# Reordering the per-group softmax-max, score, exp and output-transpose pipeline of the attention phase across the PE, ACT, DVE and SP queues

A Trainium2 kernel in raw Bass, reviewed for correctness before it was run.

## The reference

~~~python
import numpy as np
import jax
import jax.numpy as jnp
def _softmax(x, axis=-1):
    return jax.nn.softmax(x, axis=axis)
def _gelu(x):
    return jax.nn.gelu(x, approximate=True)
def _silu(x):
    return jax.nn.silu(x)
def _sigmoid(x):
    return jax.nn.sigmoid(x)
def _layernorm(x, axis=-1, eps=1e-05):
    m = jnp.mean(x, axis=axis, keepdims=True)
    v = jnp.var(x, axis=axis, keepdims=True)
    return (x - m) / jnp.sqrt(v + eps)
def _scatter_add(tgt, idx, src, axis=0):
    return tgt.at[idx].add(src)
def _segment_sum(src, seg, n):
    return jax.ops.segment_sum(src, seg, n)
kernel_name = 'mk_lm_tower_d1_tok_ids1024_r4_1a863f'
def setup_inputs(seed: int=0):
    np.random.seed(seed)
    _w = jnp.asarray
    def _rec_inputs():
        import jax
        import jax.numpy as jnp
        _rk = jax.random.key(seed)
        x = jax.random.randint(jax.random.fold_in(_rk, 1), (4, 512), 0, 256, jnp.int32)
        return x
    x = _rec_inputs()
    def _L0_tok_setup():
        import jax, jax.numpy as jnp
        import numpy as np
        B, T, V = (8, 512, 256)
        key = jax.random.key(seed)
        k1, k2, k3, k4, k5 = jax.random.split(key, 5)
        idx = jax.random.randint(k1, (B, T), 0, V)
        v = 0.02 * jax.random.normal(k2, (T, 1), dtype=jnp.float32)
        Wk = 0.02 * jax.random.normal(k3, (V, V), dtype=jnp.float32)
        Wq = 0.02 * jax.random.normal(k4, (V, V), dtype=jnp.float32)
        Wv = 0.02 * jax.random.normal(k5, (V, V), dtype=jnp.float32)
        return {'idx': idx, 'v': v, 'Wk': Wk, 'Wq': Wq, 'Wv': Wv}
    _L0_tok_all = _L0_tok_setup()
    _L0_tok_in = {k: v for k, v in _L0_tok_all.items() if k in ('v', 'Wk', 'Wq', 'Wv')}
    del _L0_tok_all
    def _L0_attn_setup():
        import jax, jax.numpy as jnp
        import numpy as np
        EMBED = 256
        HEADS = 16
        HEAD_DIM = EMBED // HEADS
        key = jax.random.key(seed)
        k1, k2, k3, k4, k5 = jax.random.split(key, 5)
        scale = 1.0 / np.sqrt(EMBED)
        return {'x': jax.random.normal(k1, (4, 512, EMBED), dtype=jnp.float32), 'qkv_w': jax.random.uniform(k2, (3 * EMBED, EMBED), minval=-scale, maxval=scale, dtype=jnp.float32), 'qkv_b': jax.random.uniform(k3, (3 * EMBED,), minval=-scale, maxval=scale, dtype=jnp.float32), 'out_w': jax.random.uniform(k4, (EMBED, EMBED), minval=-scale, maxval=scale, dtype=jnp.float32), 'out_b': jax.random.uniform(k5, (EMBED,), minval=-scale, maxval=scale, dtype=jnp.float32)}
    _L0_attn_all = _L0_attn_setup()
    _L0_attn_in = {k: v for k, v in _L0_attn_all.items() if k in ('qkv_w', 'qkv_b', 'out_w', 'out_b')}
    del _L0_attn_all
    def _L0_ffn_setup():
        import jax, jax.numpy as jnp
        import numpy as np
        LORA_DIM = 16
        LORA_TOKEN_INDEX = 1
        B, S, D, H = (4, 512, 256, 1024)
        key = jax.random.key(seed)
        ks = jax.random.split(key, 6)
        x = jax.random.normal(ks[0], (B, S, D), dtype=jnp.float32)
        W1 = jax.random.normal(ks[1], (H, D), dtype=jnp.float32) * 0.02
        b1 = jnp.zeros((H,), dtype=jnp.float32)
        W2 = jax.random.normal(ks[2], (D, H), dtype=jnp.float32) * 0.02
        b2 = jnp.zeros((D,), dtype=jnp.float32)
        scale = jnp.asarray(0.001, dtype=jnp.float32)
        return {'x': x, 'W1': W1, 'b1': b1, 'W2': W2, 'b2': b2, 'scale': scale}
    _L0_ffn_all = _L0_ffn_setup()
    _L0_ffn_in = {k: v for k, v in _L0_ffn_all.items() if k in ('W1', 'b1', 'W2', 'b2', 'scale')}
    del _L0_ffn_all
    return {'x': x, 'L0_tok_v': _L0_tok_in['v'], 'L0_tok_Wk': _L0_tok_in['Wk'], 'L0_tok_Wq': _L0_tok_in['Wq'], 'L0_tok_Wv': _L0_tok_in['Wv'], 'L0_attn_qkv_w': _L0_attn_in['qkv_w'], 'L0_attn_qkv_b': _L0_attn_in['qkv_b'], 'L0_attn_out_w': _L0_attn_in['out_w'], 'L0_attn_out_b': _L0_attn_in['out_b'], 'L0_ffn_W1': _L0_ffn_in['W1'], 'L0_ffn_b1': _L0_ffn_in['b1'], 'L0_ffn_W2': _L0_ffn_in['W2'], 'L0_ffn_b2': _L0_ffn_in['b2'], 'L0_ffn_scale': _L0_ffn_in['scale']}
def reference(x, L0_tok_v, L0_tok_Wk, L0_tok_Wq, L0_tok_Wv, L0_attn_qkv_w, L0_attn_qkv_b, L0_attn_out_w, L0_attn_out_b, L0_ffn_W1, L0_ffn_b1, L0_ffn_W2, L0_ffn_b2, L0_ffn_scale):
    import jax
    import jax.numpy as jnp
    def _L0_tok_ref(idx, v, Wk, Wq, Wv):
        import jax, jax.numpy as jnp
        import numpy as np
        B, T, V = (8, 512, 256)
        Tn = v.shape[0]
        Vn = Wk.shape[0]
        e = jax.nn.one_hot(idx, Vn, dtype=jnp.float32)
        pos = jnp.arange(Tn)
        rel = jnp.clip(pos[:, None] - pos[None, :], 0)
        pos_embd = jnp.tril(v[rel, 0])
        layer_one = jnp.einsum('ts,bsv->btv', pos_embd, e)
        K = layer_one @ Wk.T
        Q = e @ Wq.T
        attention = jnp.einsum('btv,bsv->bts', Q, K)
        causal = jnp.tril(jnp.ones((Tn, Tn), dtype=bool))
        masked_attention = jnp.where(causal, attention, 0.0)
        output = jnp.einsum('bts,bsv->btv', masked_attention, e @ Wv.T)
        logits = output + 0.001
        return logits
    def _L0_attn_ref(x, qkv_w, qkv_b, out_w, out_b):
        import jax, jax.numpy as jnp
        import numpy as np
        EMBED = 256
        HEADS = 16
        HEAD_DIM = EMBED // HEADS
        b, n, _ = x.shape
        qkv = (jnp.einsum('bne,fe->bnf', x, qkv_w) + qkv_b).reshape(b, n, 3, HEADS, HEAD_DIM)
        q, k, v = (qkv[:, :, 0], qkv[:, :, 1], qkv[:, :, 2])
        scores = jnp.einsum('bnhd,bmhd->bhnm', q, k) / jnp.sqrt(jnp.float32(HEAD_DIM))
        attn = jax.nn.softmax(scores, axis=-1)
        out = jnp.einsum('bhnm,bmhd->bnhd', attn, v).reshape(b, n, EMBED)
        return jnp.einsum('bne,fe->bnf', out, out_w) + out_b
    def _L0_ffn_ref(x, W1, b1, W2, b2, scale):
        import jax, jax.numpy as jnp
        import numpy as np
        LORA_DIM = 16
        LORA_TOKEN_INDEX = 1
        B, S, D, H = (4, 512, 256, 1024)
        Bx, Sx, Dx = x.shape
        Hx = W1.shape[0]
        lt = jax.lax.dynamic_slice_in_dim(x, LORA_TOKEN_INDEX, LORA_DIM, axis=1)
        even = lt[:, ::2, :]
        odd = lt[:, 1::2, :]
        m1 = (even[:, :4, :, None] * odd[:, :4, None, :]).reshape(Bx, Hx, Dx)
        m2 = (even[:, 4:, :, None] * odd[:, 4:, None, :]).reshape(Bx, Dx, Hx)
        h = jnp.einsum('bsd,hd->bsh', x, W1) + scale * jnp.einsum('bsd,bhd->bsh', x, m1) + b1
        h = jax.nn.gelu(h, approximate=False)
        out = jnp.einsum('bsh,oh->bso', h, W2) + scale * jnp.einsum('bsh,boh->bso', h, m2) + b2
        return out
    h = _L0_tok_ref(x, L0_tok_v, L0_tok_Wk, L0_tok_Wq, L0_tok_Wv)
    h = h + _L0_attn_ref(_layernorm(h, axis=-1), L0_attn_qkv_w, L0_attn_qkv_b, L0_attn_out_w, L0_attn_out_b)
    h = h + _L0_ffn_ref(_layernorm(h, axis=-1), L0_ffn_W1, L0_ffn_b1, L0_ffn_W2, L0_ffn_b2, L0_ffn_scale)
    return h
_drawn_inputs = setup_inputs
def setup_inputs(seed=0):
    import zlib
    import numpy as np
    out = dict(_drawn_inputs(seed))
    spreads = {'L0_ffn_b1': (0.0, 0.1), 'L0_ffn_b2': (0.0, 0.1)}
    factors = {}
    for name, (base, spread) in spreads.items():
        noise = np.random.default_rng([zlib.crc32(name.encode()), seed]).standard_normal(out[name].shape)
        drawn = base * np.exp(spread * noise) if base else spread * noise
        out[name] = jnp.asarray(drawn.astype(out[name].dtype))
    for name, factor in factors.items():
        out[name] = (out[name] * factor).astype(out[name].dtype)
    return out
~~~

## The kernel before

This version deadlocked:

~~~text
DeadlockException: Deadlock detected!
simulate(): machine quiescent with 9 timeline(s) still parked — deadlock:
  core 0 I-121: parked on SemWait { wait: SyncWait { sync_type: semaphore, id: 146, ant_name: Some("scoresT"), wait_mode: sem_ge_reg, wait_value: None, wait_reg: Some("SP_tmp_118") }, receive_overhead_ns: 0 }
  core 0 I-1585: parked on SemWait { wait: SyncWait { sync_type: semaphore, id: 152, ant_name: Some("att_out"), wait_mode: sem_ge_reg, wait_value: None, wait_reg: Some("PE_tmp_1214") }, receive_overhead_ns: 12 }
  core 0 I-214: parked on SemWait { wait: SyncWait { sync_type: semaphore, id: 129, ant_name: Some("eps_added"), wait_mode: sem_ge_reg, wait_value: None, wait_reg: Some("Pool_tmp_211") }, receive_overhead_ns: 35 }
  core 0 I-216: parked on DeviceAcquire { device: Engine { engine: Pool, component: WAIT_STAGE }, role: OTHER, parts: DeviceParts { mask: 65535, mode: 0 } }
  core 0 I-352: parked on SemWait { wait: SyncWait { sync_type: semaphore, id: 146, ant_name: Some("scoresT"), wait_mode: sem_ge_reg, wait_value: None, wait_reg: Some("Activation_tmp_349") }, receive_overhead_ns: 8 }
  core 0 I-354: parked on DeviceAcquire { device: Engine { engine: Activation, component: WAIT_STAGE }, role: OTHER, parts: DeviceParts { mask: 65535, mode: 0 } }
  core 0 I-356: parked on DeviceAcquire { device: Engine { engine: Activation, component: WAIT_STAGE }, role: OTHER, parts: DeviceParts { mask: 65535, mode: 0 } }
[cut]
~~~

~~~python
from contextlib import ExitStack
import numpy as np
import concourse.bass as bass
from concourse import mybir
F32 = mybir.dt.float32
F32R = mybir.dt.float32r
I32 = mybir.dt.int32
ALU = mybir.AluOpType
ACT = mybir.ActivationFunctionType
AX = mybir.AxisListType
P = 128
B, T = 4, 512
D = 256
HID = 1024
HEADS, HD = 16, 16
NT = T // P
ND = D // P
NH = HID // P
GH = 4
NG = HEADS // GH
GR = GH * HD
VW = 32
MAXROW = 96
STK = MAXROW + 2
EPS = 1e-5
RING = 3
def tower_kernel(nc, A):
    ctx = ExitStack()
    with ctx:
        def sb(name, shape, dt=F32):
            return ctx.enter_context(nc.sbuf_tensor(name, shape, dt))
        def sem(name):
            return ctx.enter_context(nc.semaphore(name))
        ident = sb("ident", [P, P])
        causal = sb("causal", [P, P])
        iota_free = sb("iota_free", [P, D])
        row_id = sb("row_id", [P, ND])
        select = sb("select", [P, 8, P])
        minus_half = sb("minus_half", [P, NT])
        toep = [sb(f"toep_{c}", [P, T], F32R) for c in "hl"]
        g_mat = [sb(f"g_mat_{c}", [P, ND, D], F32R) for c in "hl"]
        wvT = [sb(f"wvT_{c}", [P, ND, D], F32R) for c in "hl"]
        wqkvT = [sb(f"wqkvT_{c}", [P, ND, 3 * D], F32R) for c in "hl"]
        woT = [sb(f"woT_{c}", [P, ND, D], F32R) for c in "hl"]
        w1T = sb("w1T", [P, ND, HID])
        w2T = sb("w2T", [P, NH, D])
        qk_bias = sb("qk_bias", [P, 4])
        v_bias = sb("v_bias", [P, D])
        out_bias = sb("out_bias", [P, D])
        b1_col = sb("b1_col", [P, NH])
        b2_row = sb("b2_row", [P, D])
        scale = sb("scale", [P, 1])
        idx_row = sb("idx_row", [P, B * T], I32)
        idx_col_i = sb("idx_col_i", [P, B * NT], I32)
        idx_col = sb("idx_col", [P, B * NT])
        onehot = sb("onehot", [P, NT, D], F32R)
        onehotT = sb("onehotT", [P, ND, T], F32R)
        pool_a = sb("pool_a", [P, 8704], F32R)
        h = sb("h", [P, NT, D])
        xn = sb("xn", [P, NT, D])
        xT = [sb(f"xT_{c}", [P, ND, T], F32R) for c in "hl"]
        stats = sb("stats", [P, NT, 6])
        mean_var = sb("mean_var", [P, NT, 2])
        var_eps = sb("var_eps", [P, NT])
        rstd = sb("rstd", [P, NT])
        k_stack = sb("k_stack", [P, 2, GH * T], F32R)
        q_stack = sb("q_stack", [P, 2, GH * T], F32R)
        v_ext = sb("v_ext", [P, NT, HEADS, VW])
        probs = sb("probs", [P, 8192])
        row_max = sb("row_max", [P, 2, GH * NT])
        neg_max = [sb(f"neg_max_{c}", [GH * NT, 2, P], F32R) for c in "hl"]
        attT = sb("attT", [P, T])
        inv_sum = sb("inv_sum", [P, NT, GH])
        odd_scaled = sb("odd_scaled", [P, ND, 8])
        hidT = [sb(f"hidT_{c}", [P, RING, T], F32R) for c in "hl"]
        def cut(at, *shape):
            n = int(np.prod(shape))
            names = " ".join(f"d{i}" for i in range(len(shape)))
            sizes = {f"d{i}": s for i, s in enumerate(shape[1:], 1)}
            v = pool_a[:, at:at + n]
            return v if len(shape) == 1 else v.rearrange(f"p ({names}) -> p {names}", **sizes)
        mixT = [cut(0, ND, T), cut(1024, ND, T)]
        qgT = [cut(2048, ND, T), cut(3072, ND, T)]
        ev = cut(4096, NT, 2, D)
        tri = [k * T - P * (k * (k - 1) // 2) for k in range(NT)]
        att = [cut(6144, 1280), cut(6144 + 1280, 1280)]
        qk = [cut(0, 4, T), cut(2048, 4, T)]
        w1_now = [cut(0, ND, HID), cut(2048, ND, HID)]
        w2_now = [cut(4096, NH, D), cut(6144, NH, D)]
        probs_ring = probs[:, :].rearrange("p (u h m n) -> p u h m n", u=2, h=GH, m=2)
        w1_full = probs[:, 0:2048].rearrange("p (j n) -> p j n", j=ND)
        w2_full = probs[:, 2048:4096].rearrange("p (k n) -> p k n", k=NH)
        gelu = probs[:, 4096:8192].rearrange("p (k n) -> p k n", k=NH)
        wstage = probs[:, :]
        def pb(name, shape):
            return ctx.enter_context(nc.psum_tensor(name, shape, F32))
        pair = [pb("pair0", [P, 2, T]), pb("pair1", [P, 2, T])]
        duo = pb("duo", [P, 2, T])
        solo = [pb("solo0", [P, T]), pb("solo1", [P, T])]
        bank = [pair[0][:, 0, :], pair[0][:, 1, :], pair[1][:, 0, :], pair[1][:, 1, :],
                duo[:, 0, :], duo[:, 1, :], solo[0][:, :], solo[1][:, :]]
        loaded = sem("loaded")
        w_loaded = [sem(f"w_loaded{i}") for i in range(4)]
        consts = sem("consts")
        split_h, split_l = sem("split_h"), sem("split_l")
        g_made, g_split_h = sem("g_made"), sem("g_split_h")
        v_set, stacks_set = sem("v_set"), sem("stacks_set")
        idx_ready = sem("idx_ready")
        S = {n: sem(n) for n in (
            "onehot_made", "qg_sum", "mix_sum", "ev_sum", "qg_h", "qg_l", "mix_h", "mix_l", "ev_act", "ev_dve",
            "att_sum", "att_masked", "att_h", "att_l", "tok_sum", "h_made",
            "eps_added", "rstd_made", "xn_made", "turned", "xT_h", "xT_l", "odd_made",
            "qk_sum", "qk_h", "qk_l", "v_sum", "v_made",
            "scores", "reduced", "max_turned", "max_h", "max_l",
            "scoresT", "exped", "pv_done", "attT_made", "att_turned", "recip", "att_out",
            "bias_added", "proj_sum", "resid", "b2_added", "bcast",
            "w1_made", "w1_h", "w1_l", "w2_made", "w2_h", "w2_l",
            "hid_sum", "gelu_made", "hid_h", "hid_l", "hid_used", "out_made")}
        stack_in = [sem("stack_in0"), sem("stack_in1")]
        max_in = [sem("max_in0"), sem("max_in1")]
        h_free = sem("h_free")
        def seq_waits(eng, b, count):
            def wait(name, k):
                eng.wait_ge(S[name], b * count[name] + k)
            return wait
        COUNT = dict(
            onehot_made=6, qg_sum=4, mix_sum=2, ev_sum=4, qg_h=2, qg_l=2, mix_h=2, mix_l=2, ev_act=2, ev_dve=2,
            att_sum=4, att_masked=4, att_h=4, att_l=4, tok_sum=4, h_made=4,
            eps_added=2, rstd_made=2, xn_made=8, turned=6, xT_h=6, xT_l=6, odd_made=2,
            qk_sum=4, qk_h=4, qk_l=4, v_sum=2, v_made=4,
            scores=64, reduced=64, max_turned=4, max_h=4, max_l=4,
            scoresT=32, exped=32, pv_done=8, attT_made=4, att_turned=4, recip=4, att_out=4,
            bias_added=4, proj_sum=4, resid=4, b2_added=4, bcast=4,
            w1_made=4, w1_h=4, w1_l=4, w2_made=2, w2_h=2, w2_l=2,
            hid_sum=8, gelu_made=8, hid_h=8, hid_l=8, hid_used=8, out_made=4)
        def f32(ap):
            return ap.bitcast(F32)
        SPLITS = [(toep, 0, T, 0), (wvT, T, ND * D, 0), (wqkvT, 1024, ND * 3 * D, 1), (woT, 2560, ND * D, 1)]
        def flat(t):
            v = t[:]
            return v if len(v.shape) == 2 else v.rearrange("p a b -> p (a b)")
        block = ctx.enter_context(nc.Block())
        @block.sync
        def _(sp):
            sp.dma_start(wstage[:, 3072:3584].rearrange("p (k n) -> p k n", k=ND),
                         A["wq"].rearrange("(k p) n -> p k n", p=P)).then_inc(w_loaded[2], 16)
            sp.dma_start(wstage[:, 3584:4096].rearrange("p (k n) -> p k n", k=ND),
                         A["wk"].rearrange("(k p) n -> p k n", p=P)).then_inc(w_loaded[2], 16)
            sp.dma_start(wstage[:, 0:T], bass.AP(A["v_pad"].tensor, 0, [[1, P], [1, T]])).then_inc(w_loaded[0], 16)
            sp.dma_start(wstage[:, T:1024].rearrange("p (k n) -> p k n", k=ND),
                         A["wvT"].rearrange("(k p) n -> p k n", p=P)).then_inc(w_loaded[0], 16)
            sp.dma_start(idx_col_i[:, :], A["idx_cols"]).then_inc(loaded, 16)
            sp.dma_start(idx_row[:, :], A["idx"].partition_broadcast(P)).then_inc(loaded, 16)
            sp.dma_start(wstage[:, 1024:2560].rearrange("p (k n) -> p k n", k=ND),
                         A["wqkvT"].rearrange("(k p) n -> p k n", p=P)).then_inc(w_loaded[1], 16)
            sp.dma_start(wstage[:, 2560:3072].rearrange("p (k n) -> p k n", k=ND),
                         A["woT"].rearrange("(k p) n -> p k n", p=P)).then_inc(w_loaded[1], 16)
            sp.dma_start(qk_bias[:, :], A["qk_bias"]).then_inc(loaded, 16)
            sp.dma_start(v_bias[:, :], A["v_bias"].partition_broadcast(P)).then_inc(loaded, 16)
            sp.dma_start(out_bias[:, :], A["out_bias"].partition_broadcast(P)).then_inc(loaded, 16)
            sp.dma_start(b1_col[:, :], A["b1_col"]).then_inc(loaded, 16)
            sp.dma_start(b2_row[:, :], A["b2"].partition_broadcast(P)).then_inc(loaded, 16)
            sp.dma_start(scale[:, :], A["scale"].partition_broadcast(P)).then_inc(loaded, 16)
            sp.dma_start(w1T[:, :, :], A["w1T"].rearrange("(k p) n -> p k n", p=P)).then_inc(loaded, 16)
            sp.dma_start(w2T[:, :, :], A["w2T"].rearrange("(k p) n -> p k n", p=P)).then_inc(loaded, 16)
            sp.sem_inc(h_free, 1)
            sp.wait_ge(stacks_set, 1)
            with sp.Fori(0, B) as b:
                wait = seq_waits(sp, b, COUNT)
                def stack(g):
                    fb, at = g // 2, GR * (g % 2)
                    for dst, f, parts in ((k_stack, 2 + fb, (0, 1, 0)), (q_stack, fb, (0, 0, 1))):
                        for slot, part in enumerate(parts):
                            sp.dma_start(f32(dst[HD * slot:HD * (slot + 1), g % 2, :]),
                                         f32(qk[part][at:at + GR, f, :])).then_inc(stack_in[g % 2], 16)
                def stack_max(g):
                    wait("max_h", g + 1)
                    wait("max_l", g + 1)
                    for part in range(2):
                        sp.dma_start(f32(q_stack[MAXROW + part:MAXROW + part + 1, g % 2, :]),
                                     f32(neg_max[part][:, g % 2, :])).then_inc(max_in[g % 2], 16)
                wait("qk_h", 2)
                wait("qk_l", 2)
                stack(0)
                stack(1)
                stack_max(0)
                wait("qk_h", 4)
                wait("qk_l", 4)
                wait("scoresT", 8)
                stack(2)
                stack_max(1)
                wait("scoresT", 16)
                stack(3)
                stack_max(2)
                stack_max(3)
                for i in range(NT):
                    wait("out_made", i + 1)
                    sp.dma_start(A["out"][b, P * i:P * (i + 1), :], h[:, i, :]).then_inc(h_free, 16)
            sp.wait_ge(h_free, 64 * B + 1)
        @block.gpsimd
        def _(pool):
            pool.memset(ident[:, :], 0.0).then_inc(consts, 1)
            pool.memset(causal[:, :], 1.0).then_inc(consts, 1)
            pool.memset(select[:, :, :], 0.0).then_inc(consts, 1)
            pool.memset(minus_half[:, :], -0.5).then_inc(consts, 1)
            pool.iota(iota_free[:, :], [[1, D]], base=0, channel_multiplier=0,
                      allow_small_or_imprecise_dtypes=True).then_inc(consts, 1)
            pool.iota(row_id[:, :], [[P, ND]], base=0, channel_multiplier=1,
                      allow_small_or_imprecise_dtypes=True).then_inc(consts, 1)
            pool.wait_ge(consts, 6)
            pool.affine_select(out=ident[:, :], in_=ident[:, :], compare_op=ALU.not_equal, fill=1.0,
                               base=0, pattern=[[-1, P]], channel_multiplier=1).then_inc(consts, 1)
            pool.affine_select(out=causal[:, :], in_=causal[:, :], compare_op=ALU.is_ge, fill=0.0,
                               base=0, pattern=[[1, P]], channel_multiplier=-1).then_inc(consts, 1)
            pool.affine_select(out=select[:, :, :], in_=select[:, :, :], compare_op=ALU.not_equal, fill=1.0,
                               base=-1, pattern=[[-2, 8], [0, P]], channel_multiplier=1).then_inc(consts, 1)
            for n, (dst, at, width, load) in enumerate(SPLITS):
                pool.wait_ge(w_loaded[load], 32)
                pool.tensor_scalar(flat(dst[0]), wstage[:, at:at + width], 1.0, 0.0, ALU.mult, ALU.add)\
                    .then_inc(split_h, 1)
            pool.memset(v_ext[:, :, :, HD:VW], 0.0).then_inc(v_set, 1)
            pool.wait_ge(v_set, 1)
            pool.memset(v_ext[:, :, :, HD:HD + 1], 1.0).then_inc(v_set, 1)
            with pool.Fori(0, B) as b:
                wait = seq_waits(pool, b, COUNT)
                def inverse_std(n):
                    wait("eps_added", n + 1)
                    pool.tensor_tensor(rstd[:, :], var_eps[:, :], minus_half[:, :], ALU.pow)\
                        .then_inc(S["rstd_made"], 1)
                inverse_std(0)
                wait("xn_made", NT)
                for i in range(NT):
                    pool.tensor_tensor(h[:, i, :], h[:, i, :], out_bias[:, :], ALU.add)\
                        .then_inc(S["bias_added"], 1)
                inverse_std(1)
                wait("xn_made", 2 * NT)
                for i in range(NT):
                    pool.tensor_tensor(h[:, i, :], h[:, i, :], b2_row[:, :], ALU.add)\
                        .then_inc(S["b2_added"], 1)
        @block.scalar
        def _(act):
            for j in range(ND):
                act.wait_ge(g_made, j + 1)
                act.activation(g_mat[0][:, j, :], bank[j][:, 0:D], ACT.Copy).then_inc(g_split_h, 1)
            with act.Fori(0, B) as b:
                wait = seq_waits(act, b, COUNT)
                def turned_high(n):
                    for j in range(ND):
                        wait("turned", ND * n + j + 1)
                        act.activation(xT[0][:, j, :], bank[(2, 4, 2)[n] + j], ACT.Copy).then_inc(S["xT_h"], 1)
                for j in range(ND):
                    wait("qg_sum", 2 * j + 1)
                    act.activation(qgT[0][:, j, :], bank[2 * j], ACT.Copy).then_inc(S["qg_h"], 1)
                for j in range(ND):
                    wait("mix_sum", j + 1)
                    act.activation(mixT[0][:, j, :], bank[4 + j], ACT.Copy).then_inc(S["mix_h"], 1)
                for n, i in enumerate((0, 2)):
                    wait("ev_sum", i + 1)
                    act.activation(ev[:, i, :, :], bank[(6, 7, 0, 1)[i]], ACT.Copy).then_inc(S["ev_act"], 1)
                for k in range(NT):
                    wait("att_masked", k + 1)
                    act.activation(att[0][:, tri[k]:tri[k] + T - P * k], bank[2 + k][:, P * k:T], ACT.Copy)\
                        .then_inc(S["att_h"], 1)
                act.wait_ge(h_free, b * 64 + 1)
                for i in range(NT):
                    wait("tok_sum", i + 1)
                    act.activation(h[:, i, :], bank[(6, 7, 0, 1)[i]][:, 0:D], ACT.Copy, bias=0.001)\
                        .then_inc(S["h_made"], 1)
                turned_high(0)
                for n, f in enumerate((2, 0, 3, 1)):
                    wait("qk_sum", n + 1)
                    act.activation(qk[0][:, f, :], bank[(0, 1, 6, 7)[n]], ACT.Identity, bias=qk_bias[:, f:f + 1])\
                        .then_inc(S["qk_h"], 1)
                def max_high(g):
                    wait("max_turned", g + 1)
                    act.activation(neg_max[0][:, g % 2, :], bank[7][0:GH * NT, 0:P], ACT.Copy, scale=-1.0)\
                        .then_inc(S["max_h"], 1)
                max_high(0)
                for g in range(NG):
                    for half in range(2):
                        u = 2 * g + half
                        for i in range(GH):
                            n = GH * u + i
                            wait("scoresT", n + 1)
                            if u >= 2 and i == 0:
                                wait("pv_done", u - 1)
                            act.activation(probs_ring[:, u % 2, i, :, :], pair[n % 2][:, :, :], ACT.Exp,
                                           scale=float(HD) ** -0.5).then_inc(S["exped"], 1)
                            if half == 0 and i == 1 and g + 1 < NG:
                                max_high(g + 1)
                            if half == 0 and i == 3 and g >= 1:
                                wait("pv_done", 2 * g)
                                act.activation(attT[:, :], bank[6], ACT.Copy).then_inc(S["attT_made"], 1)
                wait("pv_done", 2 * NG)
                act.activation(attT[:, :], bank[6], ACT.Copy).then_inc(S["attT_made"], 1)
                turned_high(1)
                turned_high(2)
                for i in range(4):
                    wait("w1_made", i + 1)
                    cols = slice(D * i, D * (i + 1))
                    act.activation(w1_now[0][:, :, cols], w1_full[:, :, cols], ACT.Copy).then_inc(S["w1_h"], 1)
                for j in range(ND):
                    wait("w2_made", j + 1)
                    act.activation(w2_now[0][:, j::ND, :], w2_full[:, j::ND, :], ACT.Copy).then_inc(S["w2_h"], 1)
                def hidden_high(k):
                    if k >= RING:
                        wait("hid_used", k - RING + 1)
                    act.wait_ge(S["gelu_made"], b * NH + k + 1)
                    act.activation(hidT[0][:, k % RING, :], gelu[:, k, :], ACT.Copy).then_inc(S["hid_h"], 1)
                for k in range(NH):
                    wait("hid_sum", k + 1)
                    act.activation(gelu[:, k, :], bank[2 + k % 4], ACT.Gelu, bias=b1_col[:, k:k + 1])\
                        .then_inc(S["gelu_made"], 1)
                    if k:
                        hidden_high(k - 1)
                hidden_high(NH - 1)
        @block.vector
        def _(dve):
            for t in (k_stack, q_stack):
                dve.memset(f32(t[32:64, :, :]), 0.0)
                dve.memset(f32(t[64:96, :, :]), 0.0)
            dve.memset(f32(k_stack[MAXROW:STK, :, :]), 1.0).then_inc(stacks_set, 1)
            dve.wait_ge(loaded, 16 * 10)
            dve.tensor_copy(idx_col[:, :], idx_col_i[:, :]).then_inc(idx_ready, 1)
            for n, (dst, at, width, load) in enumerate(SPLITS):
                dve.wait_ge(split_h, n + 1)
                dve.tensor_tensor(flat(dst[1]), wstage[:, at:at + width], f32(flat(dst[0])), ALU.subtract)\
                    .then_inc(split_l, 1)
            for j in range(ND):
                dve.wait_ge(g_split_h, j + 1)
                dve.tensor_tensor(g_mat[1][:, j, :], bank[j][:, 0:D], f32(g_mat[0][:, j, :]), ALU.subtract)\
                    .then_inc(split_l, 1)
            dve.wait_ge(idx_ready, 1)
            dve.wait_ge(consts, 9)
            with dve.Fori(0, B) as b:
                wait = seq_waits(dve, b, COUNT)
                def norm(n):
                    for i in range(NT):
                        wait("resid" if n else "h_made", i + 1)
                        dve.bn_stats(stats[:, i, :], h[:, i, :])
                    dve.drain()
                    for i in range(NT):
                        dve.bn_aggr(mean_var[:, i, :], stats[:, i, :])
                    dve.drain()
                    dve.tensor_scalar(var_eps[:, :], mean_var[:, :, 1], EPS, None, ALU.add)\
                        .then_inc(S["eps_added"], 1)
                    wait("rstd_made", n + 1)
                    for i in range(NT):
                        dve.tensor_scalar(xn[:, i, :], h[:, i, :], mean_var[:, i, 0:1], rstd[:, i:i + 1],
                                          ALU.subtract, ALU.mult).then_inc(S["xn_made"], 1)
                def turned_low(n):
                    for j in range(ND):
                        wait("xT_h", ND * n + j + 1)
                        dve.tensor_tensor(xT[1][:, j, :], bank[(2, 4, 2)[n] + j], f32(xT[0][:, j, :]),
                                          ALU.subtract).then_inc(S["xT_l"], 1)
                for k in range(ND):
                    dve.tensor_scalar(onehotT[:, k, :], idx_row[:, bass.ds(b * T, T)], row_id[:, k:k + 1], None,
                                      ALU.is_equal).then_inc(S["onehot_made"], 1)
                for i in range(NT):
                    dve.tensor_scalar(onehot[:, i, :], iota_free[:, :], idx_col[:, bass.ds(b * NT + i, 1)], None,
                                      ALU.is_equal).then_inc(S["onehot_made"], 1)
                for j in range(ND):
                    wait("qg_sum", 2 * j + 2)
                    dve.tensor_copy(qgT[1][:, j, :], bank[2 * j + 1]).then_inc(S["qg_l"], 1)
                for j in range(ND):
                    wait("mix_h", j + 1)
                    dve.tensor_tensor(mixT[1][:, j, :], bank[4 + j], f32(mixT[0][:, j, :]), ALU.subtract)\
                        .then_inc(S["mix_l"], 1)
                for n, i in enumerate((1, 3)):
                    wait("ev_sum", i + 1)
                    dve.tensor_copy(ev[:, i, :, :], bank[(6, 7, 0, 1)[i]]).then_inc(S["ev_dve"], 1)
                def att_low(k):
                    wait("att_h", k + 1)
                    cols = slice(tri[k], tri[k] + T - P * k)
                    dve.tensor_tensor(att[1][:, cols], bank[2 + k][:, P * k:T], f32(att[0][:, cols]),
                                      ALU.subtract).then_inc(S["att_l"], 1)
                for k in range(NT):
                    wait("att_sum", k + 1)
                    diag = bank[2 + k][:, P * k:P * (k + 1)]
                    dve.tensor_tensor(diag, diag, causal[:, :], ALU.mult).then_inc(S["att_masked"], 1)
                    if k:
                        att_low(k - 1)
                att_low(NT - 1)
                norm(0)
                turned_low(0)
                for n, f in enumerate((2, 0, 3, 1)):
                    wait("qk_h", n + 1)
                    dve.scalar_tensor_tensor(out=qk[1][:, f, :], in0=bank[(0, 1, 6, 7)[n]],
                                             scalar=qk_bias[:, f:f + 1], in1=f32(qk[0][:, f, :]),
                                             op0=ALU.add, op1=ALU.subtract).then_inc(S["qk_l"], 1)
                for i in range(NT):
                    wait("v_sum", i // 2 + 1)
                    dve.tensor_tensor(
                        v_ext[:, i, :, 0:HD],
                        bank[4 + i // 2][:, D * (i % 2):D * (i % 2 + 1)].rearrange("p (h d) -> p h d", d=HD),
                        v_bias[:, :].rearrange("p (h d) -> p h d", d=HD), ALU.add).then_inc(S["v_made"], 1)
                def max_of(n):
                    g = n // (GH * NT)
                    at = n % (GH * NT)
                    wait("scores", n + 1)
                    dve.reduce_max(row_max[:, g % 2, at:at + 1], bank[4 + n % 2], axis=AX.X)\
                        .then_inc(S["reduced"], 1)
                def max_low(g):
                    wait("max_h", g + 1)
                    dve.scalar_tensor_tensor(out=neg_max[1][:, g % 2, :], in0=bank[7][0:GH * NT, 0:P], scalar=-1.0,
                                             in1=f32(neg_max[0][:, g % 2, :]), op0=ALU.mult, op1=ALU.subtract)\
                        .then_inc(S["max_l"], 1)
                def normalise(g):
                    wait("att_turned", g + 1)
                    o = bank[7].rearrange("p (n h w) -> p n h w", n=NT, h=GH)
                    dve.reciprocal(inv_sum[:, :, :], o[:, :, :, HD]).then_inc(S["recip"], 1)
                    wait("recip", g + 1)
                    dve.tensor_tensor(
                        xn[:, :, GR * g:GR * (g + 1)].rearrange("p n (h d) -> p n h d", h=GH), o[:, :, :, 0:HD],
                        inv_sum[:, :, :].unsqueeze(3).broadcast_to([P, NT, GH, HD]), ALU.mult)\
                        .then_inc(S["att_out"], 1)
                def w1_low(i):
                    wait("w1_h", i + 1)
                    cols = slice(D * i, D * (i + 1))
                    dve.tensor_tensor(w1_now[1][:, :, cols], w1_full[:, :, cols], f32(w1_now[0][:, :, cols]),
                                      ALU.subtract).then_inc(S["w1_l"], 1)
                MG = GH * NT
                for n in range(MG):
                    max_of(n)
                max_low(0)
                for n in range(MG, 2 * MG):
                    max_of(n)
                for g in range(NG):
                    if g + 1 < NG:
                        max_low(g + 1)
                    if g + 2 < NG:
                        for n in range(MG):
                            max_of(MG * (g + 2) + n)
                            if n == MG // 2 + 1 and g >= 1:
                                normalise(g - 1)
                    elif g >= 1:
                        normalise(g - 1)
                normalise(NG - 1)
                turned_low(1)
                for i in range(NT):
                    wait("bias_added", i + 1)
                    wait("proj_sum", i + 1)
                    dve.tensor_tensor(h[:, i, :], bank[i][:, 0:D], h[:, i, :], ALU.add).then_inc(S["resid"], 1)
                norm(1)
                turned_low(2)
                for j in range(ND):
                    dve.tensor_scalar(odd_scaled[:, j, :], bank[2 + j][:, 2:18:2], scale[:, 0:1], None, ALU.mult)\
                        .then_inc(S["odd_made"], 1)
                wait("odd_made", ND)
                for i in range(4):
                    wait("bcast", i // 2 + 1)
                    for j in range(ND):
                        last = dve.scalar_tensor_tensor(
                            out=w1_full[:, j, D * i:D * (i + 1)], in0=bank[6 + i // 2][:, D * (i % 2):D * (i % 2 + 1)],
                            scalar=odd_scaled[:, j, i:i + 1], in1=w1T[:, j, D * i:D * (i + 1)],
                            op0=ALU.mult, op1=ALU.add)
                    last.then_inc(S["w1_made"], 1)
                    if i:
                        w1_low(i - 1)
                w1_low(3)
                for j in range(ND):
                    for i in range(4):
                        wait("bcast", 2 + i // 2 + 1)
                        last = dve.scalar_tensor_tensor(
                            out=w2_full[:, j::ND, 64 * i:64 * (i + 1)],
                            in0=bank[i // 2][:, D * (i % 2):D * (i % 2 + 1)].rearrange("p (q r) -> p r q", r=4),
                            scalar=odd_scaled[:, j, 4 + i:5 + i], in1=w2T[:, j::ND, 64 * i:64 * (i + 1)],
                            op0=ALU.mult, op1=ALU.add)
                    last.then_inc(S["w2_made"], 1)
                for j in range(ND):
                    wait("w2_h", j + 1)
                    dve.tensor_tensor(w2_now[1][:, j::ND, :], w2_full[:, j::ND, :], f32(w2_now[0][:, j::ND, :]),
                                      ALU.subtract).then_inc(S["w2_l"], 1)
                for k in range(NH):
                    wait("hid_h", k + 1)
                    if k >= RING:
                        wait("hid_used", k - RING + 1)
                    dve.tensor_tensor(hidT[1][:, k % RING, :], gelu[:, k, :], f32(hidT[0][:, k % RING, :]),
                                      ALU.subtract).then_inc(S["hid_l"], 1)
                for i in range(NT):
                    wait("b2_added", i + 1)
                    wait("hid_used", NH)
                    dve.tensor_tensor(h[:, i, :], bank[(0, 1, 6, 7)[i]][:, 0:D], h[:, i, :], ALU.add)\
                        .then_inc(S["out_made"], 1)
        @block.tensor
        def _(pe):
            def split_product(out, lhs, rhs, inner):
                passes = [(k, a, c) for k in range(inner) for a, c in ((0, 0), (0, 1), (1, 0))]
                for n, (k, a, c) in enumerate(passes):
                    last = pe.matmul(out, lhs(a, k), rhs(c, k), start=(n == 0), stop=(n == len(passes) - 1))
                return last
            wq = wstage[:, 3072:3584].rearrange("p (k n) -> p k n", k=ND)
            wk = wstage[:, 3584:4096].rearrange("p (k n) -> p k n", k=ND)
            pe.wait_ge(w_loaded[2], 32)
            for j in range(ND):
                for k in range(ND):
                    last = pe.matmul(bank[j][:, 0:D], wq[:, k, P * j:P * (j + 1)], wk[:, k, :],
                                     start=(k == 0), stop=(k == ND - 1))
                last.then_inc(g_made, 1)
            pe.wait_ge(split_l, len(SPLITS) + ND)
            pe.wait_ge(consts, 9)
            pe.wait_ge(v_set, 2)
            with pe.Fori(0, B) as b:
                wait = seq_waits(pe, b, COUNT)
                wait("onehot_made", 2)
                for j in range(ND):
                    for part in range(2):
                        for k in range(ND):
                            last = pe.matmul(bank[2 * j + part], g_mat[part][:, k, P * j:P * (j + 1)],
                                             onehotT[:, k, :], start=(k == 0), stop=(k == ND - 1))
                        last.then_inc(S["qg_sum"], 1)
                wait("onehot_made", 6)
                for j in range(ND):
                    for part in range(2):
                        for k in range(NT):
                            last = pe.matmul(bank[4 + j][:, P * k:T], onehot[:, k, P * j:P * (j + 1)],
                                             toep[part][:, 0:T - P * k], start=(part == 0 and k == 0),
                                             stop=(part == 1 and k == NT - 1))
                    last.then_inc(S["mix_sum"], 1)
                for i in range(NT):
                    if i == 2:
                        wait("qg_h", 1)
                    if i == 3:
                        wait("qg_l", 1)
                    for part in range(2):
                        for k in range(ND):
                            last = pe.matmul(bank[(6, 7, 0, 1)[i]][:, D * part:D * (part + 1)],
                                             onehotT[:, k, P * i:P * (i + 1)], wvT[part][:, k, :],
                                             start=(k == 0), stop=(k == ND - 1))
                    last.then_inc(S["ev_sum"], 1)
                wait("qg_h", 2)
                wait("qg_l", 2)
                wait("mix_h", 2)
                wait("mix_l", 2)
                for k in range(NT):
                    split_product(bank[2 + k][:, P * k:T], lambda a, j: mixT[a][:, j, P * k:P * (k + 1)],
                                  lambda c, j: qgT[c][:, j, P * k:T], ND).then_inc(S["att_sum"], 1)
                wait("ev_act", 2)
                wait("ev_dve", 2)
                for i in range(NT):
                    wait("att_h", i + 1)
                    wait("att_l", i + 1)
                    split_product(bank[(6, 7, 0, 1)[i]][:, 0:D],
                                  lambda a, k: att[a][:, tri[k] + P * (i - k):tri[k] + P * (i - k + 1)],
                                  lambda c, k: ev[:, k, c, :], i + 1).then_inc(S["tok_sum"], 1)
                def turn(n):
                    for j in range(ND):
                        for i in range(NT):
                            last = pe.transpose(bank[(2, 4, 2)[n] + j][:, P * i:P * (i + 1)],
                                                xn[:, i, P * j:P * (j + 1)], ident[:, :])
                        last.then_inc(S["turned"], 1)
                wait("xn_made", NT)
                turn(0)
                wait("xT_h", ND)
                wait("xT_l", ND)
                for n, f in enumerate((2, 0, 3, 1)):
                    split_product(bank[(0, 1, 6, 7)[n]], lambda a, k: wqkvT[a][:, k, P * f:P * (f + 1)],
                                  lambda c, k: xT[c][:, k, :], ND).then_inc(S["qk_sum"], 1)
                for i in range(NT):
                    last = split_product(bank[4 + i // 2][:, D * (i % 2):D * (i % 2 + 1)],
                                         lambda a, k: xT[a][:, k, P * i:P * (i + 1)],
                                         lambda c, k: wqkvT[c][:, k, 2 * D:3 * D], ND)
                    if i % 2:
                        last.then_inc(S["v_sum"], 1)
                def scores_for_max(n):
                    g, hd, i = n // (GH * NT), n // NT % GH, n % NT
                    if n < 2:
                        wait("v_made", 2 * n + 2)
                    else:
                        wait("reduced", n - 1)
                    if n % (GH * NT) == 0:
                        pe.wait_ge(stack_in[g % 2], b * 192 + 96 * (g // 2 + 1))
                    at = T * hd
                    pe.matmul(bank[4 + n % 2], q_stack[0:80, g % 2, at + P * i:at + P * (i + 1)],
                              k_stack[0:80, g % 2, at:at + T], start=True, stop=True).then_inc(S["scores"], 1)
                def turn_max(g):
                    wait("reduced", GH * NT * (g + 1))
                    if g == 0:
                        wait("qk_h", 4)
                        wait("qk_l", 4)
                    else:
                        if g >= 2:
                            wait("att_out", g - 1)
                        wait("max_l", g)
                    pe.transpose(bank[7][0:GH * NT, 0:P], row_max[:, g % 2, :], ident[:, :])\
                        .then_inc(S["max_turned"], 1)
                def scoresT_pair(u, i):
                    g, half, n = u // 2, u % 2, GH * u + i
                    if half == 0 and i == 0:
                        pe.wait_ge(max_in[g % 2], b * 64 + 32 * (g // 2 + 1))
                    if n >= 2:
                        wait("exped", n - 1)
                    for m in range(2):
                        at = T * i + P * (2 * half + m)
                        last = pe.matmul(pair[n % 2][:, m, :], k_stack[0:STK, g % 2, at:at + P],
                                         q_stack[0:STK, g % 2, T * i:T * (i + 1)], start=True, stop=True)
                    last.then_inc(S["scoresT"], 1)
                def weigh_values(u, m):
                    g, half = u // 2, u % 2
                    if m == 0:
                        wait("exped", GH * (u + 1))
                        if half == 0 and g >= 1:
                            wait("attT_made", g)
                    for i in range(GH):
                        last = pe.matmul(bank[6][VW * i:VW * (i + 1), :], v_ext[:, 2 * half + m, GH * g + i, :],
                                         probs_ring[:, u % 2, i, m, :], start=(half == 0 and m == 0),
                                         stop=(half == 1 and m == 1))
                    if m == 1:
                        last.then_inc(S["pv_done"], 1)
                def turn_out(g):
                    wait("attT_made", g + 1)
                    if g + 1 < NG:
                        wait("max_l", min(g + 2, NG))
                    for i in range(NT):
                        last = pe.transpose(bank[7][:, P * i:P * (i + 1)], attT[:, P * i:P * (i + 1)], ident[:, :])
                    last.then_inc(S["att_turned"], 1)
                MG = GH * NT
                for n in range(MG):
                    scores_for_max(n)
                turn_max(0)
                for n in range(MG, 2 * MG):
                    scores_for_max(n)
                for u in range(2 * NG):
                    g, half = u // 2, u % 2
                    for i in range(GH):
                        scoresT_pair(u, i)
                        if half == 0 and i == 0 and g + 1 < NG:
                            turn_max(g + 1)
                        if g + 2 < NG and not half:
                            pass
                        if i % 2 and u >= 1:
                            weigh_values(u - 1, i // 2)
                    if half == 1:
                        if g + 2 < NG:
                            for n in range(MG):
                                scores_for_max(MG * (g + 2) + n)
                        if g >= 1:
                            turn_out(g - 1)
                weigh_values(2 * NG - 1, 0)
                weigh_values(2 * NG - 1, 1)
                turn_out(NG - 1)
                wait("att_out", NG)
                turn(1)
                wait("xT_h", 2 * ND)
                wait("xT_l", 2 * ND)
                for i in range(NT):
                    split_product(bank[i][:, 0:D], lambda a, k: xT[a][:, k, P * i:P * (i + 1)],
                                  lambda c, k: woT[c][:, k, :], ND).then_inc(S["proj_sum"], 1)
                wait("xn_made", 2 * NT)
                turn(2)
                for n, to in enumerate((6, 7, 0, 1)):
                    for i in range(2):
                        last = pe.matmul(bank[to][:, D * i:D * (i + 1)], select[:, 2 * n + i, :], xn[:, 0, :],
                                         start=True, stop=True)
                    last.then_inc(S["bcast"], 1)
                wait("xT_h", 3 * ND)
                wait("xT_l", 3 * ND)
                wait("odd_made", ND)
                def up(k):
                    if k % 2 == 0:
                        wait("w1_h", k // 2 + 1)
                        wait("w1_l", k // 2 + 1)
                    if k >= 4:
                        wait("gelu_made", k - 3)
                    split_product(bank[2 + k % 4], lambda a, j: w1_now[a][:, j, P * k:P * (k + 1)],
                                  lambda c, j: xT[c][:, j, :], ND).then_inc(S["hid_sum"], 1)
                AHEAD = 3
                for k in range(AHEAD):
                    up(k)
                wait("w2_h", ND)
                wait("w2_l", ND)
                for k in range(NH):
                    wait("hid_h", k + 1)
                    wait("hid_l", k + 1)
                    for i in range(NT):
                        for n, (a, c) in enumerate(((0, 0), (0, 1), (1, 0))):
                            last = pe.matmul(bank[(0, 1, 6, 7)[i]][:, 0:D],
                                             hidT[a][:, k % RING, P * i:P * (i + 1)], w2_now[c][:, k, :],
                                             start=(k == 0 and n == 0), stop=(k == NH - 1 and n == 2))
                    last.then_inc(S["hid_used"], 1)
                    if k + AHEAD < NH:
                        up(k + AHEAD)
                wait("out_made", NT)
def _layouts(x, tok_v, tok_Wk, tok_Wq, tok_Wv, qkv_w, qkv_b, out_w, out_b, W1, b1, W2, b2, scale):
    idx = np.asarray(x)
    qkv_w, qkv_b = np.asarray(qkv_w), np.asarray(qkv_b)
    order = [part * D + (g * GH + hd) * HD + d
             for part in range(2) for g in range(NG) for d in range(HD) for hd in range(GH)]
    rows = np.concatenate([qkv_w[order], qkv_w[2 * D:]])
    return {
        "idx": idx.reshape(-1),
        "idx_cols": idx.reshape(B, NT, P)[:, :, ::-1].transpose(2, 0, 1).reshape(P, B * NT),
        "v_pad": np.concatenate([np.zeros(P - 1, np.float32), np.asarray(tok_v)[:, 0]]),
        "wq": np.asarray(tok_Wq), "wk": np.asarray(tok_Wk), "wvT": np.asarray(tok_Wv).T,
        "wqkvT": rows.T,
        "qk_bias": qkv_b[order].reshape(4, P).T, "v_bias": qkv_b[2 * D:],
        "woT": np.asarray(out_w).T, "out_bias": np.asarray(out_b),
        "w1T": np.asarray(W1).T, "b1_col": np.asarray(b1).reshape(NH, P).T,
        "w2T": np.asarray(W2).T, "b2": np.asarray(b2), "scale": np.asarray(scale).reshape(1),
    }
def kernel(**inputs):
    import concourse.bacc as _bacc
    from concourse.bass_utils import run_bass_kernel_spmd as _run
    names = ["x", "L0_tok_v", "L0_tok_Wk", "L0_tok_Wq", "L0_tok_Wv", "L0_attn_qkv_w", "L0_attn_qkv_b",
             "L0_attn_out_w", "L0_attn_out_b", "L0_ffn_W1", "L0_ffn_b1", "L0_ffn_W2", "L0_ffn_b2", "L0_ffn_scale"]
    laid = _layouts(*(inputs[n] for n in names))
    nc = _bacc.Bacc("TRN2", target_bir_lowering=False, num_devices=1)
    arrays, A = {}, {}
    for name, a in laid.items():
        a = np.ascontiguousarray(a)
        arrays[f"in_{name}_dram"] = a
        A[name] = nc.dram_tensor(f"in_{name}_dram", a.shape, mybir.dt.from_np(a.dtype), kind="ExternalInput").ap()
    A["out"] = nc.dram_tensor("out_dram", (B, T, D), F32, kind="ExternalOutput").ap()
    tower_kernel(nc, A)
    r = _run(nc, [arrays], core_ids=[0])
    return r.results[0]["out_dram"]
~~~

## The change

The attention phase handles four groups of four heads. For each group it needs row maxima before the transposed scores can be exponentiated. This version computes the maxima of group g+1 while group g is exponentiated: two `scores_for_max` matmuls follow each `scoresT_pair`, and `turn_max(g + 1)` closes the group. ACT negates the turned maxima after the group's exponentials, DVE takes the low part after its reductions, and SP interleaves `stack_max(g + 1)` with `stack(g + 2)`. Bank 7, shared by the turned maxima and the turned outputs, is passed back and forth through `max_l` and `att_out`.

~~~diff
--- before.py
+++ after.py
@@ -185,15 +185,13 @@
                 stack(1)
                 stack_max(0)
                 wait("qk_h", 4)
                 wait("qk_l", 4)
-                wait("scoresT", 8)
-                stack(2)
-                stack_max(1)
-                wait("scoresT", 16)
-                stack(3)
-                stack_max(2)
-                stack_max(3)
+                for g in range(NG - 1):
+                    stack_max(g + 1)
+                    if g + 2 < NG:
+                        wait("scoresT", 8 * (g + 1))
+                        stack(g + 2)
                 for i in range(NT):
                     wait("out_made", i + 1)
                     sp.dma_start(A["out"][b, P * i:P * (i + 1), :], h[:, i, :]).then_inc(h_free, 16)
             sp.wait_ge(h_free, 64 * B + 1)
@@ -285,13 +283,13 @@
                             if u >= 2 and i == 0:
                                 wait("pv_done", u - 1)
                             act.activation(probs_ring[:, u % 2, i, :, :], pair[n % 2][:, :, :], ACT.Exp,
                                            scale=float(HD) ** -0.5).then_inc(S["exped"], 1)
-                            if half == 0 and i == 1 and g + 1 < NG:
-                                max_high(g + 1)
                             if half == 0 and i == 3 and g >= 1:
                                 wait("pv_done", 2 * g)
                                 act.activation(attT[:, :], bank[6], ACT.Copy).then_inc(S["attT_made"], 1)
+                    if g + 1 < NG:
+                        max_high(g + 1)
                 wait("pv_done", 2 * NG)
                 act.activation(attT[:, :], bank[6], ACT.Copy).then_inc(S["attT_made"], 1)
                 turned_high(1)
                 turned_high(2)
@@ -422,20 +420,16 @@
                 MG = GH * NT
                 for n in range(MG):
                     max_of(n)
                 max_low(0)
-                for n in range(MG, 2 * MG):
-                    max_of(n)
                 for g in range(NG):
+                    for n in range(MG):
+                        if g + 1 < NG:
+                            max_of(MG * (g + 1) + n)
+                        if n == 11 and g >= 1:
+                            normalise(g - 1)
                     if g + 1 < NG:
                         max_low(g + 1)
-                    if g + 2 < NG:
-                        for n in range(MG):
-                            max_of(MG * (g + 2) + n)
-                            if n == MG // 2 + 1 and g >= 1:
-                                normalise(g - 1)
-                    elif g >= 1:
-                        normalise(g - 1)
                 normalise(NG - 1)
                 turned_low(1)
                 for i in range(NT):
                     wait("bias_added", i + 1)
@@ -577,12 +571,12 @@
                     wait("reduced", GH * NT * (g + 1))
                     if g == 0:
                         wait("qk_h", 4)
                         wait("qk_l", 4)
+                    elif g == 1:
+                        wait("max_l", 1)
                     else:
-                        if g >= 2:
-                            wait("att_out", g - 1)
-                        wait("max_l", g)
+                        wait("att_out", g - 1)
                     pe.transpose(bank[7][0:GH * NT, 0:P], row_max[:, g % 2, :], ident[:, :])\
                         .then_inc(S["max_turned"], 1)
                 def scoresT_pair(u, i):
                     g, half, n = u // 2, u % 2, GH * u + i
@@ -609,34 +603,31 @@
                         last.then_inc(S["pv_done"], 1)
                 def turn_out(g):
                     wait("attT_made", g + 1)
                     if g + 1 < NG:
-                        wait("max_l", min(g + 2, NG))
+                        wait("max_l", g + 2)
+                    else:
+                        wait("att_out", g)
                     for i in range(NT):
                         last = pe.transpose(bank[7][:, P * i:P * (i + 1)], attT[:, P * i:P * (i + 1)], ident[:, :])
                     last.then_inc(S["att_turned"], 1)
                 MG = GH * NT
                 for n in range(MG):
                     scores_for_max(n)
                 turn_max(0)
-                for n in range(MG, 2 * MG):
-                    scores_for_max(n)
                 for u in range(2 * NG):
                     g, half = u // 2, u % 2
                     for i in range(GH):
                         scoresT_pair(u, i)
-                        if half == 0 and i == 0 and g + 1 < NG:
-                            turn_max(g + 1)
-                        if g + 2 < NG and not half:
-                            pass
+                        if g + 1 < NG:
+                            for n in range(2):
+                                scores_for_max(MG * (g + 1) + 8 * half + 2 * i + n)
                         if i % 2 and u >= 1:
                             weigh_values(u - 1, i // 2)
-                    if half == 1:
-                        if g + 2 < NG:
-                            for n in range(MG):
-                                scores_for_max(MG * (g + 2) + n)
-                        if g >= 1:
+                        if half == 1 and i == 1 and g >= 1:
                             turn_out(g - 1)
+                    if half == 1 and g + 1 < NG:
+                        turn_max(g + 1)
                 weigh_values(2 * NG - 1, 0)
                 weigh_values(2 * NG - 1, 1)
                 turn_out(NG - 1)
                 wait("att_out", NG)
~~~

## The check

The check is the build for the chip, then a run in the instruction-level simulator with its race detector on. The run must end, and the outputs must be finite and agree with the reference within bounds. The ways it can end:

A. it passes
B. a data race: two accesses to the same memory (SBUF, PSUM or DRAM) that nothing orders, a PSUM bank conflict among them
C. a semaphore race: a wait that different increments can meet, or an increment or clear that is not ordered with a wait and can change what the wait sees
D. deadlock or hang: instructions wait on each other for ever, whether the build finds the cycle, the simulator stops, or the run times out
E. NaN or inf turns up in an output or on the way
F. wrong values: finite, but they differ from the reference by more than the check allows
G. a read of memory that was never written or still holds another tile's data, or an access out of bounds
H. the build refuses the kernel: no space, an operand or instruction that the hardware rules do not allow, or a check of the builder such as low-precision accumulation
I. the chip stops the program with an error

## The review, before the run

**Cycle between the queues (highest risk, since the earlier version deadlocked here).**
- Group 0: `turn_max(0)` needs `reduced` 16 and `qk_h`/`qk_l` 4. `max_high(0)`, `max_low(0)` and `stack_max(0)` then fill `max_in[0]` to 32, which u=0 needs.
- u=0,1: scores 16..31 need `stack_in[1]` 96, already issued, and `reduced` up to 30. DVE runs `max_of(16..31)` with no wait of its own on ACT after `max_low(0)`.
- `turn_max(1)` needs `reduced` 32 and `max_l` 1. ACT reaches `max_high(1)` after exps 0..7, whose scoresT precede `turn_max(1)` on PE.
- SP does `stack_max(1)`, then waits for `scoresT` 8 (already met), then `stack(2)`. At u=2, PE needs `max_in[1]` 32 first and `stack_in[0]` 192 second, the same order.
- Normalise: DVE places `normalise(0)` after `max_of(43)`. Score 43 is 32+8+2·1+1, issued at u=3, i=1, just before `turn_out(0)`. Score 45 needs `reduced` 44, which `max_of(43)` already gave. Score 46 needs 45, which follows `normalise(0)`.
- `turn_out(0)` needs `attT_made` 1. ACT makes it at u=2, i=3 after `pv_done` 2, from `weigh_values(1,1)` at u=2. It also needs `max_l` 2, from the end of DVE's g=0.
- `turn_max(2)` needs `att_out` 1 and `reduced` 48; both follow. Groups 2 and 3 repeat this. Without further scores, `normalise(2)` waits only for `att_turned` 3.
- The tail runs `weigh_values(7,*)`, `pv_done` 8, `attT_made` 4, `turn_out(3)`, `normalise(3)`. No cycle found.

**Bank 7.** The sequence is max0, max1, out0, max2, out1, max3, out2, out3. The guards are `max_l` 1, `max_l` 2, `att_out` 1, `max_l` 3, `att_out` 2, `max_l` 4, `att_out` 3. `max_l` follows `max_h`, so the ACT read is covered as well.

**Bank 6 and attT.** A new group's first `weigh_values` waits `attT_made` g. ACT rewrites `attT` only after `pv_done` 2g, which PE signals after `turn_out(g-2)`. Safe.

**Banks 0–5.** scoresT pairs wait `exped` n-1. Score banks wait `reduced` n-1, and the first two wait `v_made` 2 and 4. Safe.

**Stacks.** `stack(2)` overwrites slot 0 after `scoresT` 8, behind scores 0..15 and pairs 0..7. `stack(3)` waits for 16. `stack_max(2)` and `stack_max(3)` follow those waits on SP. Safe.

**row_max and neg_max.** Scores for group g+2 are issued after `turn_max(g)`, so the `row_max` slot is free. `max_high(g+2)` follows a PE wait on `max_in` for group g, so the DMA read of `neg_max` is over.

**probs ring.** Writing u waits `pv_done` u-1, so the last reader of that slot, u-2, is done.

**Counts per trip.** scores and reduced are 16+48=64. max_turned, max_h and max_l are 1+3=4. scoresT and exped are 32, pv_done 8, attT_made, att_turned and att_out 4. stack_in is 2·96=192 and max_in 2·32=64. All match `COUNT` and the literal multipliers. The second DMA batch on either semaphore starts only after PE has passed the first wait.

**Same-engine hazards.** `normalise` waits on `recip` before reading `inv_sum`. Its next write follows an `att_out` wait carried through PE.

**After attention.** Projection waits `xT_h`/`xT_l` 4. `turn(2)` and `bcast` wait `xn_made` 8. `up` waits for `odd_made` and the splits, and `hidT` reuse waits `hid_used`. The next trip's `h` write waits `h_free` b·64+1. The LoRA layouts (tokens 1,3,… and 2,4,…; k=2r+j, o=64i+q) match the reference reshape.

**Numerics and build.** The arithmetic and operand forms are unchanged: the row maximum is still subtracted as a high and a low part, and only order and waits move.

**Least trust:** the bank 7 hand-over around `turn_out(g - 1)` and DVE's `n == 11`. Score 59 at u=5, i=1 closes it for group 2 just as score 43 does for group 1. A second, smaller doubt is that the shown deadlocked run never reached the FFN phases.

A 84%, B 4%, C 2%, D 4%, E 1%, F 3%, G 1%, H 1%, I 0%

Forecast: A.

## The result

The version passed the check.

## Why

The earlier run decides where the risk lay. In that version the PE queue called `turn_max(2)` at u=2, i=0, and `turn_max(2)` waited for `att_out` 1. The transposes of `turn_out(0)`, which lead to that count through `normalise(0)`, came later on the same queue, after the pairs and scores of u=3. PE waited for an event that only its own later instruction could start.

The log agrees. I-1585, with register `PE_tmp_1214`, is parked on `att_out`, while Activation and SP are parked on `scoresT`. That rules out PE's final `wait("att_out", NG)`, which comes after all `scoresT` pairs. The log is cut and prints no wait values, so `turn_max(2)` of the first trip follows from reading.

The old order held a second cycle that was not run. DVE placed `normalise(0)` after `max_of(57)`, while PE placed `turn_out(0)` after score 63. Score 60 needed `reduced` 59, from `max_of(58)`, which stood behind `normalise(0)`.

**The new PE order.** `turn_out(g - 1)` is called at half 1, i=1, and `turn_max(g + 1)` at the end of that unit. `turn_out(0)` therefore precedes `turn_max(2)`, and `turn_out(1)` precedes `turn_max(3)`. Each `att_out` wait now looks back to an earlier transpose.

**DVE's `n == 11`.** At g=1, `normalise(0)` follows `max_of(43)`. PE issues score 43 (32+8+2+1) at u=3, i=1, before `turn_out(0)`. Nothing up to `turn_out(0)` needs more than `reduced` 42. By count, 9 to 15 would serve. At 8, `reduced` stops at 41 and score 43 waits for 42, which is a cycle. Placing `normalise(0)` after `max_low(2)` would also close one, because `max_low(2)` needs `turn_max(2)`, which needs `att_out` 1. The variant at 8 was not run.

**ACT's `max_high(g + 1)`.** It now follows all eight exponentials of group g. Left at half 0, i=1, ACT would stop at `exped` 2 waiting for `max_turned` 2. PE would stop at pair 4, which needs `exped` 3, ahead of `turn_max(1)`. Not run.

**Bank 7.** From `turn_max(0)` to `turn_out(3)` its writers on PE run max0, max1, out0, max2, out1, max3, out2, out3. After max0, which waits for `qk_h` and `qk_l` 4, the guards are `max_l` 1, `max_l` 2, `att_out` 1, `max_l` 3, `att_out` 2, `max_l` 4 and `att_out` 3. `max_low` waits for `max_h`, so a `max_l` count covers the ACT read too. Without the new `else: wait("att_out", g)`, `turn_out(3)` could overwrite the bank while `normalise(2)` reads it.

**Stacks.** On SP, `wait("scoresT", 8 * (g + 1))` precedes `stack(g + 2)`. PE has by then finished the pairs and scores that read that slot. `stack_max(g + 2)` comes later still on SP.

**`row_max`.** Group g+2's scores are issued after `turn_max(g)` on PE, so DVE cannot overwrite maxima that are still being transposed.

**Counts.** Scores make 16+3·16=64, `max_turned` 1+3=4 and `stack_in` 2·96=192 per trip. These equal the multipliers used over all four trips.

The arithmetic did not change, and the phases after attention were reached only by the passing run. The evidence does not show how near the outputs came to the bounds, or whether the new order is faster.

## On a chip

The simulator pass leaves open whether the chip's Exp, Gelu and split float32r products stay within the same bounds; the Trainium skill's page "ScalarE: Activation LUTs" says shipped functions are fitted to an error budget and are not fp32-exact. The PSUM page says two different engines accessing the same bank and 32-partition quadrant at the same time raise an error on silicon; here such accesses are kept apart by the semaphore order, traced above for bank 7 and in the review for the other banks. No chip run or timing is shown.

## The review in hindsight

The forecast was right. The deciding step was counting score 43 as "32+8+2·1+1" and setting it against `n == 11` and `turn_out(0)`. The bank 7 sequence with its guards written out one by one completed it. Together these cover the cycle through `normalise(0)` and `turn_out(0)` and the reuse of bank 7.

There is one real gap. The review says the earlier version deadlocked "here" but never derives why. The printed log has PE parked on `att_out`, and the old `turn_max(2)` stood ahead of `turn_out(0)` on the same queue. Deriving that would have shown directly that the moved calls remove the cycle.

The matching step in the review is thin: "`turn_max(2)` needs `att_out` 1 and `reduced` 48; both follow." The conclusion is correct, but the order that makes it so deserved a line. `turn_out(0)` comes earlier on PE, and `max_of(44)` to `max_of(47)` come after `normalise(0)` on DVE.

## What to carry to other kernels

When work is reordered across in-order queues, check every wait for whether the instruction that leads to its count stands earlier or later on the waiter's own queue. The earlier run stopped because PE waited for `att_out`, whose chain started further down PE. Where a consumer is slotted into a producer loop at a fixed index, work out the last count the other queue needs before it reaches its matching step. When a bank passes between several users, list its writers in issue order and name, for each hand-over, the wait or waits that cover every reader of the earlier contents.
